# A change to a kernel

A Trainium2 kernel in Tile for eight cores. Each change is traced through the code before it is run; then its result is given, and at the end why.

## The inputs

From the reference program:

~~~python
kernel_name = 'mk_prb_d1_jaxref_r8_58dbd1'
~~~

The reference program's inputs, by name, type and shape, before any split over the cores:

~~~text
L0_attn_x: bfloat16 [16, 512, 128]
L0_attn_ln_g: bfloat16 [128]
L0_attn_ln_b: bfloat16 [128]
L0_attn_Wq: bfloat16 [128, 128]
L0_attn_bq: bfloat16 [128]
L0_attn_Wk: bfloat16 [128, 128]
L0_attn_bk: bfloat16 [128]
L0_attn_Wv: bfloat16 [128, 128]
L0_attn_bv: bfloat16 [128]
L0_ffn_router_w: bfloat16 [8, 128]
L0_ffn_expert_bias: bfloat16 [8]
L0_ffn_w1: bfloat16 [8, 256, 128]
L0_ffn_w3: bfloat16 [8, 256, 128]
L0_ffn_w2: bfloat16 [8, 128, 256]
L0_ffn_sw1: bfloat16 [2, 256, 128]
L0_ffn_sw3: bfloat16 [2, 256, 128]
L0_ffn_sw2: bfloat16 [2, 128, 256]
~~~

## The kernel

This version passes the check below.

~~~python
import ml_dtypes
import numpy as np
from concourse import mybir
import concourse.bass as bass
F32 = mybir.dt.float32
BF = mybir.dt.bfloat16
I32 = mybir.dt.int32
U32 = mybir.dt.uint32
AF = mybir.ActivationFunctionType
ALU = mybir.AluOpType
AX = mybir.AxisListType
EPS = 1e-5
SAFE_BOUND = 64.0
def input_shard_spec():
    return {"L0_attn_x": (("core_a", "core_b", "hbm"), None, None)}
def _consts():
    p = np.arange(128)
    ident = np.eye(128)
    blockones = (p[:, None] // 8 == np.arange(16)[None, :]).astype(np.float64)
    sel = np.zeros((128, 64))
    for j in range(4):
        for c in range(9):
            sel[32 * j + c, 16 * j + c] = 1.0
    bfc = np.concatenate([ident, blockones, sel], axis=1).astype(ml_dtypes.bfloat16)
    mk = (p[:, None] % 32 // 8 == np.arange(4)[None, :]).astype(np.float32)
    h = np.arange(16)
    spare_row = 32 * (h // 4) + 8 * ((h % 4 + 1) % 4)
    place = np.zeros((128, 4, 128))
    spare = np.zeros((128, 4))
    for i in h:
        place[i, i % 4, spare_row[i]] = 1.0
        spare[spare_row[i], i % 4] = 1.0
    bfc = np.concatenate([bfc, place.reshape(128, 512).astype(ml_dtypes.bfloat16)], axis=1)
    iota = np.tile(np.arange(8, dtype=np.float32)[None, :], (128, 1))
    fc = np.concatenate([mk, iota, np.eye(128), spare, 1.0 - spare], axis=1).astype(np.float32)
    return bfc, fc
def kernel(tc, ins, outs):
    nc = tc.nc
    out = outs[0]
    x = ins["L0_attn_x"]
    bfc_np, fc_np = _consts()
    bfc_d = nc.inline_tensor(bfc_np, name="bf_consts")
    fc_d = nc.inline_tensor(fc_np, name="f_consts")
    cw_d = nc.dram_tensor("cw_dram", [8, 1024], BF)
    with tc.sbuf_pool(name="sb", bufs=1) as sb, tc.sbuf_pool(name="work", bufs=2) as wk, tc.sbuf_pool(
        name="pp", bufs=9
    ) as pp, tc.psum_pool(name="psS", bufs=3) as psS, tc.psum_pool(name="psB", bufs=1) as psB:
        x_sb = sb.tile([128, 2, 4, 128], BF, name="x_sb")
        for b in range(2):
            nc.sync.dma_start(out=x_sb[:, b], in_=x[b].rearrange("(p j) d -> p j d", p=128))
        bfc = sb.tile([128, 720], BF, name="bfc")
        nc.scalar.dma_start(out=bfc[:, 0:208], in_=bfc_d[:, 0:208])
        nc.scalar.dma_start(out=bfc[:, 208:720], in_=bfc_d[:, 208:720])
        fc = sb.tile([128, 148], F32, name="fc")
        ident, blk, sel = bfc[:, 0:128], bfc[:, 128:144], bfc[:, 144:208]
        place = bfc[:, 208:720].rearrange("p (g m) -> p g m", g=4)
        spare, kept = fc[:, 140:144], fc[:, 144:148]
        kmask, iota8, identf = fc[:, 0:4], fc[:, 4:12], fc[:, 12:140]
        w1T = sb.tile([128, 20, 128], BF, name="w1T")
        w3T = sb.tile([128, 20, 128], BF, name="w3T")
        w2T = sb.tile([128, 2, 10, 128], BF, name="w2T")
        xrT = sb.tile([128, 2, 512], BF, name="xrT")
        wqkv = sb.tile([128, 3, 128], BF, name="wqkv")
        def tload(dst, src):
            nc.sync.dma_start(out=dst, in_=src, transpose=True)
        tload(w1T[:, 16:20].rearrange("p t h -> p (t h)"), ins["L0_ffn_sw1"].rearrange("e h d -> (e h) d"))
        tload(w1T[:, 0:8].rearrange("p t h -> p (t h)"), ins["L0_ffn_w1"][0:4].rearrange("e h d -> (e h) d"))
        nc.sync.dma_start(out=fc[:], in_=fc_d[:, :])
        for i, n in enumerate(("L0_attn_Wq", "L0_attn_Wk", "L0_attn_Wv")):
            nc.sync.dma_start(out=wqkv[:, i], in_=ins[n][:, :])
        tload(w1T[:, 8:16].rearrange("p t h -> p (t h)"), ins["L0_ffn_w1"][4:8].rearrange("e h d -> (e h) d"))
        tload(xrT[:].rearrange("p b t -> p (b t)"), x.rearrange("b t d -> (b t) d"))
        tload(w3T[:, 16:20].rearrange("p t h -> p (t h)"), ins["L0_ffn_sw3"].rearrange("e h d -> (e h) d"))
        tload(w3T[:, 0:16].rearrange("p t h -> p (t h)"), ins["L0_ffn_w3"].rearrange("e h d -> (e h) d"))
        tload(w2T[:, :, 8:10].rearrange("p a e d -> p a (e d)"), ins["L0_ffn_sw2"].rearrange("e d h -> (e d) h"))
        tload(w2T[:, :, 0:8].rearrange("p a e d -> p a (e d)"), ins["L0_ffn_w2"].rearrange("e d h -> (e d) h"))
        vecs = sb.tile([128, 3], BF, name="vecs")
        for i, n in enumerate(("L0_attn_ln_g", "L0_attn_ln_b", "L0_attn_bq")):
            nc.gpsimd.dma_start(out=vecs[:, i : i + 1], in_=ins[n][:].rearrange("(p o) -> p o", o=1))
        bv = sb.tile([128, 128], BF, name="bv")
        nc.gpsimd.dma_start(
            out=bv[:], in_=ins["L0_attn_bv"][:].rearrange("(o p) -> o p", o=1).to_broadcast([128, 128])
        )
        rw_n = sb.tile([8, 128], BF, name="rw_n")
        nc.gpsimd.dma_start(out=rw_n[:], in_=ins["L0_ffn_router_w"][:, :])
        eb = sb.tile([128, 8], BF, name="eb")
        nc.gpsimd.dma_start(
            out=eb[:], in_=ins["L0_ffn_expert_bias"][:].rearrange("(o p) -> o p", o=1).to_broadcast([128, 8])
        )
        epsc = sb.tile([128, 2], F32, name="epsc")
        nc.vector.memset(epsc[:, 0:1], EPS)
        nc.vector.memset(epsc[:, 1:2], EPS * EPS)
        onesb = sb.tile([128, 128], BF, name="onesb")
        nc.vector.memset(onesb[:], 1.0)
        kg = sb.tile([128, 4, 2, 512], BF, name="kg")
        vp = sb.tile([128, 2, 4, 16, 32], BF, name="vp")
        nc.gpsimd.memset(vp[:], 0.0)
        nc.gpsimd.memset(vp[:, :, :, :, 8:9], 1.0)
        warm = sb.tile([128, 2], F32, name="warm")
        nc.scalar.activation(warm[:, 0:1], epsc[:, 0:1], AF.Sqrt)
        mv = sb.tile([128, 2, 4, 2], F32, name="mv")
        rs = sb.tile([128, 2, 2, 4], F32, name="rs")
        xn = sb.tile([128, 2, 4, 128], BF, name="xn")
        xb = sb.tile([128, 2, 4, 128], BF, name="xb")
        xnT = sb.tile([128, 2, 512], BF, name="xnT")
        xaT = sb.tile([128, 2, 512], BF, name="xaT")
        def stats(b):
            sts = []
            for j in range(4):
                st = wk.tile([128, 6], F32, name="st%d" % j)
                nc.vector.bn_stats(st[:], x_sb[:, b, j])
                sts.append(st)
                if j:
                    nc.vector.bn_aggr(mv[:, b, j - 1], sts[j - 1][:])
            nc.vector.bn_aggr(mv[:, b, 3], sts[3][:])
            nc.scalar.activation(rs[:, b, 0], mv[:, b, :, 1], AF.Sqrt, bias=epsc[:, 0:1])
            nc.scalar.activation(rs[:, b, 1], mv[:, b, :, 1], AF.Sqrt, bias=epsc[:, 1:2], scale=1.0 + EPS)
        def norm_rows(b, kind, js=range(4)):
            dst = (xn, xb)[kind]
            for j in js:
                nc.vector.tensor_scalar(
                    dst[:, b, j], x_sb[:, b, j], mv[:, b, j, 0:1], rs[:, b, kind, j : j + 1], ALU.subtract, ALU.mult
                )
        tps = {}
        def norm_t(b, kind, tag):
            tp = tps[b, kind] = psB.tile([128, 512], BF, name="tp", tag=tag)
            for j in range(4):
                nc.tensor.transpose(tp[:, j * 128 : j * 128 + 128], (xn, xb)[kind][:, b, j], ident)
        def norm_evac(b, kind):
            if kind == 0:
                nc.vector.tensor_copy(xnT[:, b], tps[b, 0][:])
            else:
                nc.vector.tensor_scalar(xaT[:, b], tps[b, 1][:], vecs[:, 0:1], vecs[:, 1:2], ALU.mult, ALU.add)
        gg = sb.tile([128, 2, 20, 512], BF, name="gg")
        order = [16, 17, 18, 19] + list(range(16))
        xcw = sb.tile([128, 8, 2, 512], BF, name="xcw")
        def ffn_h1(s):
            b, pair = s // 10, s % 10
            hp = psS.tile([128, 2, 512], F32, name="hp", tag="S")
            u = order[2 * pair]
            for i in range(2):
                nc.tensor.matmul(hp[:, i], lhsT=w1T[:, u + i], rhs=xnT[:, b], start=True, stop=True)
            nc.scalar.activation(gg[:, b, u : u + 2], hp[:], AF.Silu)
        def ffn_h3(b, k, tag="h3"):
            u = order[k]
            h3 = psB.tile([128, 512], F32, name="h3", tag=tag)
            rhs = xnT[:, b] if u >= 16 else xcw[:, u // 2, b]
            nc.tensor.matmul(h3[:], lhsT=w3T[:, u], rhs=rhs, start=True, stop=True)
            nc.vector.tensor_tensor(gg[:, b, u], h3[:], gg[:, b, u], ALU.mult)
        base = sb.tile([128, 2, 4, 128], F32, name="base")
        def ffn_w2(b, qt, k0, k1, st={}):
            if k0 == 0:
                st["f"] = psB.tile([128, 512], F32, name="fp", tag="m1")
            fp = st["f"]
            for k in range(k0, k1):
                u = order[k]
                nc.tensor.matmul(
                    fp[:, 0:128],
                    lhsT=gg[:, b, u, qt * 128 : qt * 128 + 128],
                    rhs=w2T[:, u % 2, u // 2],
                    start=(k == 0),
                    stop=(k == 19),
                )
            if k1 == 20:
                nc.vector.tensor_tensor(base[:, b, qt], fp[:, 0:128], x_sb[:, b, qt], ALU.add)
        qT = sb.tile([128, 2, 512], BF, name="qT")
        qx = sb.tile([128, 3, 2, 512], BF, name="qx")
        kT = sb.tile([128, 2, 512], BF, name="kT")
        def QG(g, b, cols, r):
            return qT[r, b, cols] if g == 0 else qx[r, g - 1, b, cols]
        ps = {}
        def q_part(b, tag):
            pq = psB.tile([128, 512], F32, name="pq", tag=tag)
            nc.tensor.matmul(pq[:], lhsT=wqkv[:, 0], rhs=xaT[:, b], start=True, stop=True)
            ps["q", b] = pq
        def q_evac(b):
            nc.vector.tensor_scalar(qT[:, b], ps["q", b][:], vecs[:, 2:3], 8.0**-0.5, ALU.add, ALU.mult)
            nc.sync.dma_start(out=qx[:, :, b], in_=qT[:, b].unsqueeze(1).to_broadcast([128, 3, 512]))
        def k_part(b, tag):
            pk = psB.tile([128, 512], F32, name="pk", tag=tag)
            nc.tensor.matmul(pk[:], lhsT=wqkv[:, 1], rhs=xaT[:, b], start=True, stop=True)
            ps["k", b] = pk
        def k_evac(b):
            nc.vector.tensor_copy(kT[:, b], ps["k", b][:])
        def k_mask(b, gs):
            for g in gs:
                nc.vector.tensor_scalar(kg[:, g, b], kT[:, b], kmask[:, g : g + 1], None, ALU.mult)
        def v_part(b, tag):
            pv = psB.tile([128, 4, 128], F32, name="pv", tag=tag)
            for kt in range(4):
                nc.tensor.matmul(
                    pv[:, kt], lhsT=xaT[:, b, kt * 128 : kt * 128 + 128], rhs=wqkv[:, 2], start=True, stop=True
                )
            ps["v", b] = pv
        def v_evac(b):
            nc.vector.tensor_tensor(
                vp[:, b, :, :, 0:8],
                ps["v", b][:].rearrange("p k (h d) -> p k h d", d=8),
                bc(bv[:].rearrange("p (h d) -> p h d", d=8).unsqueeze(1), [128, 4, 16, 8]),
                ALU.add,
            )
        bc = lambda ap, sh: ap.to_broadcast(sh)
        rt = {}
        def router_a(tag):
            rp = psB.tile([128, 512], BF, name="rp", tag=tag)
            nc.tensor.transpose(rp[:, 0:8], rw_n[:], ident[0:8, 0:8])
            rt["rwT"] = sb.tile([128, 8], BF, name="rwT")
            nc.vector.tensor_copy(rt["rwT"][:], rp[:, 0:8])
        def router_mm(tag):
            rwT = rt["rwT"]
            lp = rt["lp"] = psB.tile([128, 9, 8], F32, name="lp", tag=tag)
            for t in range(8):
                lhs = xrT[:, t // 4].rearrange("d (p j) -> d j p", j=4)[:, t % 4]
                nc.tensor.matmul(lp[:, t], lhsT=lhs, rhs=rwT[:], start=True, stop=True)
            nc.tensor.matmul(lp[:, 8], lhsT=onesb[:], rhs=rwT[:], start=True, stop=True)
        def router_steps():
            lp = rt["lp"]
            S = [128, 8, 8]
            srw = sb.tile([128, 8], F32, name="srw")
            nc.vector.tensor_copy(srw[:], lp[:, 8])
            yield
            lg = sb.tile(S, F32, name="lg")
            t1 = sb.tile(S, F32, name="t1")
            mu = mv[:].rearrange("p b j s -> p (b j) s")[:, :, 0:1]
            nc.vector.tensor_tensor(t1[:], bc(mu, S), bc(srw[:].unsqueeze(1), S), ALU.mult)
            yield
            nc.vector.tensor_tensor(lg[:], lp[:, 0:8], t1[:], ALU.subtract)
            yield
            nc.vector.tensor_tensor(
                lg[:].rearrange("p (b j) e -> p b j e", b=2),
                lg[:].rearrange("p (b j) e -> p b j e", b=2),
                bc(rs[:, :, 0].unsqueeze(3), [128, 2, 4, 8]),
                ALU.mult,
            )
            yield
            nc.vector.tensor_tensor(lg[:], lg[:], bc(eb[:].unsqueeze(1), S), ALU.add)
            yield
            mx = sb.tile(S, F32, name="mx")
            ix = sb.tile(S, U32, name="ix")
            for t in range(8):
                nc.vector.max(mx[:, t], lg[:, t])
            yield
            df = rt["df"] = sb.tile([128, 8], F32, name="df")
            nc.vector.tensor_tensor(df[:], mx[:, :, 0], mx[:, :, 1], ALU.subtract)
            for t in range(8):
                nc.vector.max_index(ix[:, t], mx[:, t], lg[:, t])
            yield
            ixf = sb.tile([128, 8, 2], F32, name="ixf")
            nc.vector.tensor_copy(ixf[:], ix[:, :, 0:2])
            yield
            w12 = sb.tile([128, 2, 8], F32, name="w12")
            cw = sb.tile(S, F32, name="cw")
            cwb = rt["cwb"] = sb.tile([128, 8, 8], BF, name="cwb")
            iota = iota8.unsqueeze(1)
            nc.vector.tensor_tensor(cw[:], bc(iota, S), bc(ixf[:, :, 0:1], S), ALU.is_equal)
            nc.vector.tensor_tensor(t1[:], bc(iota, S), bc(ixf[:, :, 1:2], S), ALU.is_equal)
            yield
            th = rt["th"]
            nc.vector.tensor_scalar(w12[:, 0], th[:], 0.5, 0.5, ALU.mult, ALU.add)
            nc.vector.tensor_scalar(w12[:, 1], th[:], -0.5, 0.5, ALU.mult, ALU.add)
            yield
            nc.vector.tensor_tensor(cw[:], cw[:], bc(w12[:, 0].unsqueeze(2), S), ALU.mult)
            nc.vector.tensor_tensor(t1[:], t1[:], bc(w12[:, 1].unsqueeze(2), S), ALU.mult)
            yield
            nc.vector.tensor_tensor(cwb[:].rearrange("p e t -> p t e"), cw[:], t1[:], ALU.add)
            yield
        def router_th():
            th = rt["th"] = sb.tile([128, 8], F32, name="th")
            nc.scalar.activation(th[:], rt["df"][:], AF.Tanh, scale=0.5)
        def router_cp(tag):
            cp = rt["cp"] = psB.tile([64, 128], BF, name="cp", tag=tag)
            nc.tensor.transpose(cp[:], rt["cwb"][:].rearrange("p e t -> p (e t)"), ident)
        def router_bcast():
            cs = sb.tile([64, 128], BF, name="cs")
            nc.vector.tensor_copy(cs[:], rt["cp"][:])
            nc.sync.dma_start(out=cw_d[:, :].rearrange("e (t p) -> (e t) p", t=8), in_=cs[:])
            cwB = sb.tile([128, 2, 8, 512], BF, name="cwB")
            for b in range(2):
                nc.sync.dma_start(
                    out=cwB[:, b], in_=cw_d[:, 512 * b : 512 * b + 512].unsqueeze(0).to_broadcast([128, 8, 512])
                )
            for b in range(2):
                for e in range(8):
                    nc.gpsimd.tensor_tensor(xcw[:, e, b], xnT[:, b], cwB[:, b, e], ALU.mult)
        flag = sb.tile([1, 1], I32, name="flag")
        sq = sb.tile([128, 2, 2, 512], BF, name="sq")
        bd = {}
        def squares(b):
            nc.gpsimd.tensor_tensor(sq[:, 0, b], qT[:, b], qT[:, b], ALU.mult)
            nc.gpsimd.tensor_tensor(sq[:, 1, b], kT[:, b], kT[:, b], ALU.mult)
        def bound_mm(tag):
            np_ = psB.tile([128, 8, 2, 16], F32, name="np", tag=tag)
            for t in range(8):
                for i in range(2):
                    nc.tensor.matmul(
                        np_[:, t, i],
                        lhsT=sq[:, i, t // 4, (t % 4) * 128 : (t % 4) * 128 + 128],
                        rhs=blk,
                        start=True,
                        stop=True,
                    )
            bd["np"] = np_
        def bound_a():
            bd["nm"] = sb.tile([128, 32], F32, name="nm")
            nc.vector.tensor_reduce(bd["nm"][:], bd["np"][:].rearrange("p t i h -> p (i h) t"), op=ALU.max, axis=AX.X)
        def bound_b(tag):
            tp = psB.tile([32, 128], F32, name="nmT", tag=tag)
            nc.tensor.transpose(tp[:], bd["nm"][:], identf)
            bd["cm"] = sb.tile([32, 1], F32, name="cm32")
            nc.vector.tensor_reduce(bd["cm"][:], tp[:], op=ALU.max, axis=AX.X)
        def bound_c(tag):
            rp = psB.tile([1, 32], F32, name="rowp", tag=tag)
            nc.tensor.matmul(rp[:], lhsT=bd["cm"][:], rhs=identf[0:32, 0:32], start=True, stop=True)
            row = sb.tile([1, 32], F32, name="row")
            nc.vector.tensor_copy(row[:], rp[:])
            nc.vector.tensor_tensor(row[:, 0:16], row[:, 0:16], row[:, 16:32], ALU.mult)
            bm = sb.tile([1, 1], F32, name="bm")
            nc.vector.tensor_reduce(bm[:], row[:, 0:16], op=ALU.max, axis=AX.X)
            nc.vector.tensor_scalar(flag[:], bm[:], SAFE_BOUND * SAFE_BOUND, None, ALU.is_le)
        def true_max():
            cmx = sb.tile([128, 2, 4, 16], F32, name="cmx")
            cmb = sb.tile([128, 2, 4, 16], BF, name="cmb")
            for b in range(2):
                for h in range(16):
                    j, g = h // 4, h % 4
                    r = slice(32 * j, 32 * j + 32)
                    for qp in range(2):
                        s2 = psS.tile([128, 2, 512], F32, name="s2", tag="S")
                        for i in range(2):
                            q0 = (2 * qp + i) * 128
                            nc.tensor.matmul(
                                s2[:, i], lhsT=QG(g, b, slice(q0, q0 + 128), r), rhs=kg[r, g, b], start=True, stop=True
                            )
                        nc.vector.tensor_reduce(cmx[:, b, 2 * qp : 2 * qp + 2, h], s2[:], op=ALU.max, axis=AX.X)
            nc.vector.tensor_scalar(cmb[:], cmx[:], -1.0, None, ALU.mult)
            cmt = sb.tile([16, 2, 4, 128], BF, name="cmt")
            for b in range(2):
                cp = psB.tile([16, 4, 128], BF, name="cmp", tag="m0")
                for qt in range(4):
                    nc.tensor.transpose(cp[:, qt], cmb[:, b, qt], ident)
                nc.vector.tensor_copy(cmt[:, b], cp[:])
            for g in range(4):
                nc.vector.tensor_scalar(kg[:, g], kg[:, g], spare[:, g : g + 1], None, ALU.add)
                for b in range(2):
                    pl = psB.tile([128, 512], F32, name="pl", tag="m1")
                    nc.tensor.matmul(
                        pl[:],
                        lhsT=place[0:16, g],
                        rhs=cmt[:, b].rearrange("h q t -> h (q t)"),
                        start=True,
                        stop=True,
                    )
                    qd = qT[:, b] if g == 0 else qx[:, g - 1, b]
                    nc.vector.scalar_tensor_tensor(qd, qd, kept[:, g : g + 1], pl[:], ALU.mult, ALU.add)
        outt = sb.tile([128, 2, 4, 4, 4, 8], BF, name="outt")
        yall = sb.tile([128, 2, 4, 4, 4, 8], F32, name="yall")
        ptiles, avt = {}, {}
        groups = [(b, qh, g) for b in range(2) for qh in range(2) for g in range(4)]
        def scores(G, kp):
            b, qh, g = groups[G]
            ss = [psS.tile([128, 2, 2, 256], F32, name="s", tag="S") for _ in range(2)]
            for k2 in range(2):
                kt = 2 * kp + k2
                for j in range(4):
                    r = slice(32 * j, 32 * j + 32)
                    nc.tensor.matmul(
                        ss[j // 2][:, j % 2, k2],
                        lhsT=kg[r, g, b, kt * 128 : kt * 128 + 128],
                        rhs=QG(g, b, slice(qh * 256, qh * 256 + 256), r),
                        start=True,
                        stop=True,
                    )
            for jp in range(2):
                p = ptiles[G, kp, jp] = pp.tile([128, 2, 2, 256], BF, name="p")
                nc.scalar.activation(p[:], ss[jp][:], AF.Exp)
        def weighted(G, kp, jps=(0, 1)):
            b, qh, g = groups[G]
            if kp == 0 and 0 in jps:
                avt[G] = psB.tile([128, 512], F32, name="av", tag="m0")
            av = avt[G]
            for k2 in range(2):
                kt = 2 * kp + k2
                for jp in jps:
                    for i in range(2):
                        j = 2 * jp + i
                        nc.tensor.matmul(
                            av[32 * j : 32 * j + 32, 0:256],
                            lhsT=vp[:, b, kt, 4 * j + g],
                            rhs=ptiles[G, kp, jp][:, i, k2],
                            start=(kt == 0),
                            stop=(kt == 3),
                            skip_group_check=True,
                        )
        avss = {}
        def av_evac(G):
            avss[G] = wk.tile([128, 256], BF, name="avs")
            nc.vector.tensor_copy(avss[G][:], avt.pop(G)[:, 0:256])
        def finish(G):
            b, qh, g = groups[G]
            avs = avss.pop(G)
            ypb = psB.tile([128, 512], F32, name="yp", tag="m1")
            yp = ypb[:, 0:128].rearrange("p (q j c) -> p q j c", q=2, j=4)
            for q in range(2):
                nc.tensor.matmul(
                    yp[:, q].rearrange("p j c -> p (j c)"),
                    lhsT=avs[:, q * 128 : q * 128 + 128],
                    rhs=sel,
                    start=True,
                    stop=True,
                )
            rc = wk.tile([128, 2, 4], F32, name="rc")
            nc.vector.reciprocal(rc[:], yp[:, :, :, 8])
            qs = slice(2 * qh, 2 * qh + 2)
            nc.vector.tensor_tensor(
                yall[:, b, qs, :, g], yp[:, :, :, 0:8], bc(rc[:].unsqueeze(3), [128, 2, 4, 8]), ALU.mult
            )
            if G == 15:
                last_add(3, 4)
        def last_add(g0, g1):
            qs = slice(2, 4)
            merge = lambda ap: ap.rearrange("p q j g d -> p q j (g d)")[:, :, :, 8 * g0 : 8 * g1]
            nc.vector.tensor_tensor(
                merge(outt[:, 1, qs]),
                merge(yall[:, 1, qs]),
                merge(base[:, 1, qs].rearrange("p q (j g d) -> p q j g d", j=4, g=4)),
                ALU.add,
            )
        every = sb.tile([128, 4, 8, 256], BF, name="every")
        def send(c):
            b, qh = c // 2, c % 2
            qs = slice(2 * qh, 2 * qh + 2)
            src = outt[:, b, qs].rearrange("p q j g d -> p (q j g d)")
            if c < 3:
                nc.vector.tensor_tensor(
                    src,
                    yall[:, b, qs].rearrange("p q j g d -> p (q j g d)"),
                    base[:, b, qs].rearrange("p q d -> p (q d)"),
                    ALU.add,
                )
            with tc.collective(replica_groups=[list(range(8))], shared_outs=[every[:, c]], sems=1, stream="s%d" % c) as cc:
                (recv,) = cc.sems
                inc = cc.remote_dma_broadcast_einops(every[:, c], src, remote_sem=recv, repeat="R p f -> S p R f")
                cc.wait_inc(recv, inc, acquire=[every[:, c]])
            ov = out.rearrange("(r b) (p h f) d -> b h p r (f d)", b=2, p=128, h=2)[b, qh]
            nc.sync.dma_start(out=ov, in_=every[:, c])
        E = mybir.EngineType
        A, B = "m0", "m1"
        with tc.manual_schedule(engines={E.PE, E.Activation, E.DVE, E.Pool, E.SP}):
            wm = psS.tile([128, 512], F32, name="wm", tag="S")
            for i in range(13):
                nc.tensor.matmul(
                    wm[:].rearrange("p (a c) -> p a c", a=4),
                    lhsT=onesb[:],
                    rhs=onesb[:].unsqueeze(1).to_broadcast([128, 4, 128]),
                    start=True,
                    stop=True,
                )
            stats(0)
            stats(1)
            nc.scalar.activation(warm[:, 1:2], warm[:, 0:1], AF.Silu)
            nc.vector.reciprocal(rs[:, 0, 0], rs[:, 0, 0])
            norm_rows(0, 0)
            norm_t(0, 0, A)
            nc.vector.reciprocal(rs[:, 0, 1], rs[:, 0, 1])
            nc.vector.reciprocal(rs[:, 1], rs[:, 1])
            norm_evac(0, 0)
            norm_rows(0, 1)
            ffn_h1(0)
            ffn_h1(1)
            norm_rows(1, 0)
            ffn_h1(2)
            norm_t(0, 1, B)
            norm_evac(0, 1)
            ffn_h1(3)
            norm_t(1, 0, A)
            norm_evac(1, 0)
            router_a(A)
            ffn_h1(4)
            q_part(0, B)
            router_mm(A)
            R = router_steps()
            step = lambda: next(R)
            step()
            q_evac(0)
            step()
            norm_rows(1, 1, (0,))
            step()
            norm_rows(1, 1, (1, 2))
            ffn_h1(5)
            k_part(0, B)
            step()
            norm_rows(1, 1, (3,))
            step()
            k_evac(0)
            squares(0)
            step()
            k_mask(0, (0,))
            ffn_h1(6)
            norm_t(1, 1, A)
            norm_evac(1, 1)
            step()
            k_mask(0, (1,))
            ffn_h1(7)
            router_th()
            step()
            k_mask(0, (2,))
            step()
            ffn_h1(8)
            q_part(1, B)
            q_evac(1)
            step()
            k_part(1, A)
            k_evac(1)
            squares(1)
            step()
            k_mask(0, (3,))
            step()
            ffn_h1(9)
            v_part(0, B)
            v_evac(0)
            ffn_h1(10)
            router_cp(A)
            router_bcast()
            ffn_h1(11)
            v_part(1, A)
            v_evac(1)
            ffn_h3(0, 0, B)
            ffn_h1(12)
            bound_mm(A)
            ffn_h1(13)
            ffn_h3(0, 1, B)
            bound_a()
            ffn_h1(14)
            bound_b(A)
            ffn_h3(0, 2, B)
            ffn_h1(15)
            bound_c(A)
            ffn_h3(0, 3, B)
            ffn_h1(16)
            ffn_h3(1, 0, A)
            ffn_h1(17)
            ffn_h3(1, 1, B)
            ffn_h1(18)
            ffn_h3(1, 2, A)
            ffn_h1(19)
            ffn_h3(1, 3, B)
            nc.scalar.activation(warm[:, 1:2], warm[:, 0:1], AF.Exp)
            v = nc.values_load(flag[0:1, 0:1], min_val=0, max_val=1)
            with tc.If(v == 0):
                true_max()
            h3s = [(b, k) for b in range(2) for k in range(4, 20)]
            fs = [(b, qt) for b in range(2) for qt in range(4)]
            nh = nf = 0
            def h3(tag):
                nonlocal nh
                if nh < 32:
                    ffn_h3(*h3s[nh], tag)
                    nh += 1
            for G in range(16):
                f = nf < 8 and nh >= 16 * (fs[nf][0] + 1)
                scores(G, 0)
                if G > 1:
                    finish(G - 2)
                h3(A)
                if f:
                    ffn_w2(*fs[nf], 0, 10)
                else:
                    h3(B)
                if 2 <= G < 6:
                    k_mask(1, (G - 2,))
                scores(G, 1)
                if G:
                    weighted(G - 1, 0)
                    weighted(G - 1, 1)
                    av_evac(G - 1)
                if f:
                    ffn_w2(*fs[nf], 10, 20)
                    nf += 1
                else:
                    h3(B)
                if G < 15:
                    h3(A)
                for c, ready in ((0, 8), (1, 9), (2, 14)):
                    if G == ready:
                        send(c)
            finish(14)
            weighted(15, 0, (0,))
            while nf < 8:
                ffn_w2(*fs[nf], 0, 20)
                nf += 1
            last_add(0, 3)
            for t in range(1, 4):
                weighted(15, t // 2, (t % 2,))
            av_evac(15)
            finish(15)
            send(3)
~~~

## The check

Each version is built for the chip and then run in the instruction-level simulator with its race detector on. The run must end, and the outputs must be finite and agree with the reference within bounds. A version can fail by a data race, a semaphore race, a deadlock, NaN or inf, wrong values, a read of memory that it has not written, or a refusal by the build. The simulator fills memory that was never written with NaN and refuses most reads of bytes that still belong to an earlier tile. Tile gives a tile its slot at its first write; tiles of one tag take their slots in the order in which the code first writes them, while other ready work may be reordered; a deadlock over slots is found when the kernel is built.

## Change 1, to the kernel above

~~~diff
--- before.py
+++ after.py
@@ -118,7 +118,7 @@
         def norm_rows(b, kind, js=range(4)):
             dst = (xn, xb)[kind]
             for j in js:
-                nc.vector.tensor_scalar(
+                (nc.gpsimd if (b, kind) == (1, 1) else nc.vector).tensor_scalar(
                     dst[:, b, j], x_sb[:, b, j], mv[:, b, j, 0:1], rs[:, b, kind, j : j + 1], ALU.subtract, ALU.mult
                 )
         tps = {}
@@ -184,7 +184,9 @@
             nc.vector.tensor_copy(kT[:, b], ps["k", b][:])
         def k_mask(b, gs):
             for g in gs:
-                nc.vector.tensor_scalar(kg[:, g, b], kT[:, b], kmask[:, g : g + 1], None, ALU.mult)
+                (nc.vector if (b, g) == (0, 0) else nc.gpsimd).tensor_scalar(
+                    kg[:, g, b], kT[:, b], kmask[:, g : g + 1], None, ALU.mult
+                )
         def v_part(b, tag):
             pv = psB.tile([128, 4, 128], F32, name="pv", tag=tag)
             for kt in range(4):
@@ -216,15 +218,15 @@
         def router_steps():
             lp = rt["lp"]
             S = [128, 8, 8]
-            srw = sb.tile([128, 8], F32, name="srw")
-            nc.vector.tensor_copy(srw[:], lp[:, 8])
+            ls = sb.tile([128, 9, 8], F32, name="ls")
+            nc.vector.tensor_copy(ls[:], lp[:])
             yield
             lg = sb.tile(S, F32, name="lg")
             t1 = sb.tile(S, F32, name="t1")
             mu = mv[:].rearrange("p b j s -> p (b j) s")[:, :, 0:1]
-            nc.vector.tensor_tensor(t1[:], bc(mu, S), bc(srw[:].unsqueeze(1), S), ALU.mult)
-            yield
-            nc.vector.tensor_tensor(lg[:], lp[:, 0:8], t1[:], ALU.subtract)
+            nc.vector.tensor_tensor(t1[:], bc(mu, S), bc(ls[:, 8:9], S), ALU.mult)
+            yield
+            nc.vector.tensor_tensor(lg[:], ls[:, 0:8], t1[:], ALU.subtract)
             yield
             nc.vector.tensor_tensor(
                 lg[:].rearrange("p (b j) e -> p b j e", b=2),
@@ -464,6 +466,7 @@
             nc.vector.reciprocal(rs[:, 0, 1], rs[:, 0, 1])
             nc.vector.reciprocal(rs[:, 1], rs[:, 1])
             norm_evac(0, 0)
+            norm_rows(1, 1)
             norm_rows(0, 1)
             ffn_h1(0)
             ffn_h1(1)
@@ -482,48 +485,45 @@
             step = lambda: next(R)
             step()
             q_evac(0)
-            step()
-            norm_rows(1, 1, (0,))
-            step()
-            norm_rows(1, 1, (1, 2))
             ffn_h1(5)
+            step()
+            norm_t(1, 1, A)
             k_part(0, B)
-            step()
-            norm_rows(1, 1, (3,))
+            norm_evac(1, 1)
             step()
             k_evac(0)
             squares(0)
+            k_mask(0, (1,))
             step()
             k_mask(0, (0,))
+            step()
             ffn_h1(6)
-            norm_t(1, 1, A)
-            norm_evac(1, 1)
-            step()
-            k_mask(0, (1,))
+            q_part(1, A)
+            q_evac(1)
+            step()
             ffn_h1(7)
-            router_th()
-            step()
-            k_mask(0, (2,))
-            step()
-            ffn_h1(8)
-            q_part(1, B)
-            q_evac(1)
-            step()
-            k_part(1, A)
+            k_part(1, B)
             k_evac(1)
             squares(1)
             step()
-            k_mask(0, (3,))
+            k_mask(0, (2, 3))
+            k_mask(1, range(4))
+            ffn_h1(8)
+            router_th()
+            v_part(0, A)
+            v_evac(0)
+            step()
+            step()
+            step()
+            v_part(1, B)
+            v_evac(1)
+            step()
             step()
             ffn_h1(9)
-            v_part(0, B)
-            v_evac(0)
             ffn_h1(10)
             router_cp(A)
             router_bcast()
             ffn_h1(11)
-            v_part(1, A)
-            v_evac(1)
             ffn_h3(0, 0, B)
             ffn_h1(12)
             bound_mm(A)
@@ -566,8 +566,6 @@
                     ffn_w2(*fs[nf], 0, 10)
                 else:
                     h3(B)
-                if 2 <= G < 6:
-                    k_mask(1, (G - 2,))
                 scores(G, 1)
                 if G:
                     weighted(G - 1, 0)
~~~

### Trace

1. The diff, hunk by hunk.
- `norm_rows`: the engine becomes `nc.gpsimd` for (b, kind) == (1, 1). It touches `xb[:, 1]`, `x_sb[:, 1]`, `mv`, `rs`.
- `k_mask`: Pool for every (b, g) but (0, 0). It touches `kg`, `kT`, `kmask`.
- `router_steps`: the `srw` [128, 8] copy becomes `ls` [128, 9, 8], a copy of all of `lp` (tag m0). Later reads move to `ls`.
- `norm_rows(1, 1)` moves up, directly after `norm_evac(0, 0)`.
- The middle schedule is rewritten: places of `step()`, `norm_t(1,1)`, q/k/v parts, `router_th`, and tags m0/m1.
- Main loop: the `k_mask(1, (G - 2,))` at G = 2..5 is removed; `k_mask(1, range(4))` now comes before the `If`.

2. `norm_rows` on Pool: are the operands legal? `x_sb` and `xb` are bf16 SBUF tiles. The scalars `mv[:, b, j, 0:1]` and `rs[:, b, kind, j : j + 1]` are both fp32 [128, 1] in SBUF. No PSUM operand appears, which is what the Trainium skill's PSUM page forbids to GpSimd. All start at partition 0. The printed lines show no refusal for `gpsimd.tensor_scalar`; the kernel already uses `nc.gpsimd.tensor_tensor`.

3. Are the moved reads written in time? The new call comes after `nc.vector.reciprocal(rs[:, 1], rs[:, 1])`, which covers both kinds for b = 1. `mv[:, 1]` comes from `stats(1)`. So j = 0, 1 and 3 all read the reciprocal, not the raw square root. Tile orders DVE before Pool by the tile history. `xb[:, 1]` has one later reader, `norm_t(1, 1, A)` on PE, and that is again an ordered cross-engine edge. The slices `xb[:, 0]`, written by DVE in `norm_rows(0, 1)`, are disjoint from it.

4. `k_mask` on Pool: `kT[:, b]` is SBUF bf16, `kmask` is an fp32 SBUF slice of `fc`, and the output `kg[:, g, b]` is SBUF. Could the Q7 cores run out of step and read stale bytes? The Trainium skill's GPSIMD page says a hazard exists where a core reads partitions another core wrote. Here `squares` and `k_mask` read DVE results partition by partition, and no Pool instruction in this stretch reads another Pool output across partitions. The later `xcw` products read `xnT` (DVE) and `cwB` (DMA).

5. `ls`: `router_mm` writes `lp[:, t]` for t = 0..7 and `lp[:, 8]`, so all 72 columns (288 bytes, one bank) exist before `tensor_copy(ls[:], lp[:])`. No NaN is copied. `ls[:, 8:9]` is [128, 1, 8], broadcast to [128, 8, 8], the shape that `srw[:].unsqueeze(1)` had. `ls[:, 0:8]` is [128, 8, 8], as `lp[:, 0:8]` was. Values are the same fp32 numbers. Growth is 256 bytes per partition; the large tiles (gg 40960, pool p 18432, xcw, cwB, every 16384 each) bring the total to about 185 KB, well under roughly 208 KiB.

6. Generator count. The yields are: ls, t1, lg, scale, bias, mx, df/ix, ixf, cw, w12, products, cwb: 12. The calls in the new order: 1 after `R`; 2 after `ffn_h1(5)`; 3 after `norm_evac(1, 1)`; 4 after `k_mask(0, (1,))`; 5 after `k_mask(0, (0,))`; 6 after `q_evac(1)`; 7 after `squares(1)`; 8, 9, 10 after `v_evac(0)`; 11 and 12 after `v_evac(1)`. That is 12, so there is no StopIteration and `cwb` exists before `router_cp(A)`.

7. `router_th` reads `rt["df"]`, set in step 7, and comes after step 7. `rt["th"]` is read in step 10, after `router_th`. On ACT it stands behind the Silu of `ffn_h1(8)`; that Silu needs only its PE matmuls, so DVE waiting for `th` at step 10 cannot loop back.

8. Tag m0, in order: tp(0,0), tp(1,0), rp, lp, tp(1,1), pq(1), pv(0), cp, np. Does tp(1,1) take the slot while `lp` is still to be read? In the old body step 3 read `lp[:, 0:8]`; now the only read of `lp` is step 1, ahead of `norm_t(1, 1, A)`. The `lp = rt["lp"]` binding is not used again. Then `norm_evac(1, 1)` precedes pq(1), `q_evac(1)` precedes pv(0), and `v_evac(0)` precedes cp. Each occupant has its last reader coded before the next first write.

9. Tag m1: tp(0,1), pq(0), pk(0), pk(1), pv(1), h3. `norm_evac(0, 1)` is before pq(0); `q_evac(0)` before pk(0); `k_evac(0)` before pk(1); `k_evac(1)` before pv(1); `v_evac(1)` before `ffn_h3(0, 0, B)`. The keys `ps["q", b]`, `ps["k", b]` and `ps["v", b]` match their evacuations.

10. Can in-order engines block one another? PE: ffn_h1(5), tp(1,1), pk(0). tp(1,1) needs step 1 (DVE) and `xb[:, 1]` (Pool); pk(0) needs `q_evac(0)`. DVE: step 1, `q_evac(0)`, step 2, `norm_evac(1, 1)`, step 3, `k_evac(0)`; the third waits only on earlier PE work. Pool: norm rows, `squares(0)`, `k_mask(0, 1)`, `squares(1)`, masks; these wait on DVE results that need no later Pool result. Further on, DVE's step 10 waits on ACT's tanh only, and PE's pv(1) waits on `k_evac(1)`, passed already. No cycle forms. psS has 3 slots, and the h1 tiles are released by Silu alone.

11. Inputs of the moved parts: `q_part(1, A)`, `k_part(1, B)` and `v_part(1, B)` read `xaT[:, 1]`, written by `norm_evac(1, 1)` earlier. `v_part(0, A)` reads `xaT[:, 0]`. `squares(1)` follows `q_evac(1)` and `k_evac(1)`. `bound_mm` follows both squares.

12. Removed masks: does every `kg[:, g, b]` still have a writer before use? b = 0: g = 1, 0, then (2, 3). b = 1: `range(4)`. All eight slices exist before `If(v == 0)` and before `scores(0, 0)`. In the former place the b = 1 masks ran after `true_max`, which reads `kg[r, g, 1]` and adds `spare`; written earlier, they are no longer overwritten after that correction. `scores` for G = 8..15 then read the same product values.

13. Weighing. The riskiest new access is tp(1,1) taking bank m0 right after `lp`; `nc.vector.tensor_copy(ls[:], lp[:])` in step 1 closes it, being the only reader of `lp`. The Pool tensor_scalar operands are all SBUF with fp32 scalars. A small doubt remains over builder rules for that Pool instruction, which no line shows. The forecast is a pass.

Verdict before the run: it passes the check (chance of passing: 88 in 100).

### Result

The version passed the check.

## Why change 1 passed

A near version deadlocked:

~~~text
concourse.bass_interp.DeadlockException: Deadlock detected!
Tile tp_300 (needed by I-301, InstMatmult from kernel.py::128) is waiting for a slot of tag 'm0' of pool 'psB' (bufs=1); all of that tag's slots are held by lp_279.
If the tiles on a line above must be live at the same time, raise bufs= for their tag or give some of them another tag.
Core 0, ins I-302, InstMatmult from kernel.py::128 deadlocked waiting for instruction I-301, InstMatmult from kernel.py::128 to start in instruction I-302
Core 0, ins I-303, InstMatmult from kernel.py::128 deadlocked waiting for instruction I-302, InstMatmult from kernel.py::128 to start in instruction I-303
[cut]
~~~

From that version to this one:

~~~diff
--- before.py
+++ after.py
@@ -219,13 +219,13 @@
             lp = rt["lp"]
             S = [128, 8, 8]
-            srw = sb.tile([128, 8], F32, name="srw")
-            nc.vector.tensor_copy(srw[:], lp[:, 8])
+            ls = sb.tile([128, 9, 8], F32, name="ls")
+            nc.vector.tensor_copy(ls[:], lp[:])
             yield
             lg = sb.tile(S, F32, name="lg")
             t1 = sb.tile(S, F32, name="t1")
             mu = mv[:].rearrange("p b j s -> p (b j) s")[:, :, 0:1]
-            nc.vector.tensor_tensor(t1[:], bc(mu, S), bc(srw[:].unsqueeze(1), S), ALU.mult)
-            yield
-            nc.vector.tensor_tensor(lg[:], lp[:, 0:8], t1[:], ALU.subtract)
+            nc.vector.tensor_tensor(t1[:], bc(mu, S), bc(ls[:, 8:9], S), ALU.mult)
+            yield
+            nc.vector.tensor_tensor(lg[:], ls[:, 0:8], t1[:], ALU.subtract)
             yield
             nc.vector.tensor_tensor(
~~~

The riskiest place is bank m0, which has one slot in `psB` (`bufs=1`). `norm_t(1, 1, A)` now stands after the second `step()` and before the third, and its first write needs the slot that `lp` holds.

What keeps it right is `nc.vector.tensor_copy(ls[:], lp[:])` in the first step. It copies all 9 × 8 logit columns to SBUF, and the third step then reads `ls[:, 0:8]`. The only read of `lp` therefore comes before `norm_t(1, 1, A)`.

The near version differs in `router_steps` alone: the first step copies only `lp[:, 8]`, and the third reads `lp[:, 0:8]`. There `norm_evac(1, 1)` precedes that read on DVE and needs the transposes. The transposes need the slot, and the slot needs the read.

The message names the PE side: `tp_300` waits for m0, "held by lp_279", and I-302 and I-303 queue behind I-301. That `tp_300` is `norm_t(1, 1, A)` is likely; the DVE end is cut.

The rule comes from the code and the message: on a one-slot tag under a manual schedule, a tile's last read must not stand behind work on its engine that needs the next tile.

On a chip. No chip run of this version is shown, and a pass in the simulator leaves that open.

The trace in hindsight. The forecast was right. Step 8 decided it: it asked whether tp(1,1) takes m0 while `lp` is still unread, and closed it with the full copy. Step 10 traced the same chain, but its "the third waits only on earlier PE work" is false. The third item in its DVE list is step 2, which reads `mv` and `ls`, both written by DVE; the items that wait on PE are the first, second, fourth and sixth, and the fourth, `norm_evac(1, 1)`, waits through PE on Pool's `norm_rows` as well. Step 3 also leaves out j = 2, which reads the reciprocal like the other three. The conclusion of no cycle stands.

The counts of 12 yields and 12 `step()` calls and the 256 bytes of growth recount correctly. The result settles step 13's doubt over the builder accepting the Pool `tensor_scalar`. It does not show whether the `true_max` arm of step 12 ran.

To carry over. When a transpose or matmul is moved earlier onto a one-slot PSUM tag under a manual schedule, check that every read of the previous tile, including those inside a stepped generator, is issued before any work on that engine that waits for the new tile.
